# Halo-window attention with residual, then three convolutions, over image pairs

A Trainium2 kernel in raw Bass, and a series of changes to it. Each change is traced through the code, then its result is given.

The kernel walks image pairs in bands of eight rows. For each band the tensor engine forms scores of 8 x 8 patches against 10 x 10 halo keys, the scalar and vector engines run the softmax, and the result plus the input feeds three convolutions that lag one another. Each convolution works on four transformed streams along the width: matmuls fill banks of `conv_banks` and `side_banks`, the scalar engine copies one stream out, and the vector engine adds and subtracts to rebuild the outputs. SP loads bands, carries halo slots forward by DMA and stores results, while GPSIMD zeroes buffers and hands out starting credits. Counting semaphores such as `act_read`, `dve_read`, `tile_done` and `r_ready` order the five queues.

## The inputs

The reference program's inputs, by name, type and shape:

~~~text
x: float32 [8, 128, 128, 64]
L0_conv_Q_P: float32 [64, 64]
L0_conv_K_P: float32 [64, 64]
L0_conv_V_P: float32 [64, 64]
L0_conv_ff1_kernel: float32 [3, 3, 64, 64]
L0_conv_ff1_bias: float32 [64]
L0_conv_ff2_kernel: float32 [3, 3, 64, 128]
L0_conv_ff2_bias: float32 [128]
L0_conv_ff3_kernel: float32 [3, 3, 128, 64]
L0_conv_ff3_bias: float32 [64]
~~~

## The kernel

This version passes the check below. Parts that the changes do not touch are left out, as marked.

~~~python
from contextlib import ExitStack
import concourse.bass as bass
from concourse import mybir
import numpy as np
F32 = mybir.dt.float32
F32R = mybir.dt.float32r
BF16 = mybir.dt.bfloat16
ALU = mybir.AluOpType
ACT = mybir.ActivationFunctionType
AX_X = mybir.AxisListType.X
IMAGES, H, W, C = 8, 128, 128, 64
PAIRS = IMAGES // 2
BAND = 8
BANDS = H // BAND
STEPS = BANDS + 1
ALL_STEPS = PAIRS * STEPS
PATCH = 8
HALO = PATCH + 2
KEYS = HALO * HALO
PATCHES = W // PATCH
GROUP = 4
GROUPS = PATCHES // GROUP
HALF = PATCHES // 2
WP = W + 2
WT = W // 2
RP = BAND // 2
RUN = PAIRS * BANDS
LOADS = RUN + 1
FINAL = RUN + 1
FIRST = 0
DRAIN, LAST = BANDS, BANDS + 1
NEG = -3.0e38
FULL = slice(0, 128)
LOWER, UPPER = slice(0, C), slice(C, 128)
STREAMS = (2, 1, 0, 3)
PARTS = (slice(1, 3), slice(0, 4, 3))
CONV1, CONV3, ODD, EVEN = range(4)
FILLS = 12
ACT_READS, DVE_READS, RELUS = 5, 9, 3
# ... lines 40 to 43 left out
V, MIX, ASK = 1, 2, 3
# ... lines 45 to 54 left out
def build(nc, x_bands, x_keys, qt2, kt, vbd, w1, w2, w3, b1, b2, b3, window, eye, eye16, out):
    with ExitStack() as ctx:
        def sb(name, shape, dt):
            return ctx.enter_context(nc.sbuf_tensor(name, shape, dt))
        def pb(name, shape):
            return ctx.enter_context(nc.psum_tensor(name, shape, F32))
        def sem(name):
            return ctx.enter_context(nc.semaphore(name))
# ... lines 63 to 100 left out
        dul = sb("dul", [128, RP + 1, 4, 2, WT], F32R)
        dodd = sb("dodd", [128, RP + 2, 4, 2, WT], F32)
        deven = sb("deven", [128, RP + 1, 4, 2, WT], F32)
        xc_of, xs_of = [xc], [xs]
        for t, lo in ((deven, 1), (dodd, 2)):
            flat = t[:, lo:lo + RP].rearrange("c s m i w -> c (s m i w)")
            xc_of.append(flat[:, 0:HALO * WP].rearrange("c (r w) -> c r w", w=WP))
            xs_of.append(flat[:, HALO * WP:HALO * WP + BAND * W // 2].rearrange("c (r w) -> c r w", w=W // 2))
        d_new = {CONV1: du, ODD: dodd[:, 2:RP + 2], EVEN: deven[:, 1:RP + 1]}
        at = 0
        raws = []
        for slots in (2, 2, 4, 4):
            n = slots * 3 * 128
            raws.append(work[:, at:at + n].rearrange("c (s t n) -> c s t n", s=slots, t=3))
            at += n
        half1 = work[:, at:at + 512].rearrange("c (i s n) -> c i s n", i=2, s=2)
        half2, half3 = (work[:, at + n:at + n + 512].rearrange("c (s n) -> c s n", s=4) for n in (512, 1024))
        w2_mid = dodd[:].rearrange("c s m i w -> c (s m i w)")[:, 0:1024].rearrange("c (m s n) -> c m s n", m=2, s=4)
        conv_banks = pb("conv_banks", [128, 4, 512])
        side_banks = pb("side_banks", [128, 4, 512])
        near_banks, far_banks = side_banks[:, 0:2], side_banks[:, 2:4]
        r_banks, first_banks = conv_banks[:, 2:4], conv_banks[:, 0:2]
        score_banks = (far_banks, near_banks)
        def conv2_bank(which, j):
            return conv_banks[:, bank_of(which, j)] if j < 2 else side_banks[:, 2 * (which == EVEN) + j % 2]
        const_in = sem("const_in")
        w1_in = sem("w1_in")
        w2_in = sem("w2_in")
        w3_in = sem("w3_in")
        w1_stage = [sem(f"w1{i}_stage") for i in range(2)]
        w2_stage = sem("w2_stage")
        w3_stage = sem("w3_stage")
        w1_ready = sem("w1_ready")
        w2_ready = sem("w2_ready")
        w3_ready = sem("w3_ready")
# ... lines 136 to 178 left out
        def schedule(eng, step):
# ... lines 180 to 190 left out
            for n, att in enumerate((ASK, MIX, V, 0)):
                G = RUN - 4 + n
# ... lines 193 to 224 left out
        def split_weights(engine, wait, raw, wh, wl, mid, stage):
# ... lines 226 to 232 left out
            return last
        def whole_weights(engine, wait, raw, wf, half, stage):
            g0, g1, g2 = (raw[:, :, t] for t in range(3))
            engine.tensor_tensor(half, g0, g2, ALU.add).then_inc(stage, 1)
            wait(stage, 1)
            engine.tensor_tensor(wf[:, 1], half, g1, ALU.add)
            engine.tensor_tensor(wf[:, 2], half, g1, ALU.subtract).then_inc(stage, 1)
            wait(stage, 2)
            engine.tensor_copy(wf[:, 0], g0)
            engine.tensor_scalar(wf[:, 3], g2, -1.0, None, ALU.mult)
            return engine.tensor_scalar(wf[:, 1:3], wf[:, 1:3], 0.5, None, ALU.mult)
        @block.sync
        def _(sp):
            def load_xc(b, xc=xc, xc_in=xc_in):
                sp.dma_start(xc[:], x_bands[b]).then_inc(xc_in, 16)
            def load_xs(b, xs=xs, xs_in=xs_in):
                for rows, image in ((LOWER, UPPER), (UPPER, LOWER)):
                    sp.dma_start(xs[rows], x_bands[b][image, 1:1 + BAND, 1 + W // 2:1 + W]).then_inc(xs_in, 16)
            def load_xk(b, xk=xk, xk_in=xk_in):
                sp.dma_start(xk[:], x_keys[b]).then_inc(xk_in, 16)
            def load_xr(b):
                for i in range(2):
                    for odd, rows in ((i, LOWER), (1 - i, UPPER)):
                        sp.dma_start(xr[rows, :, i],
                                     x_bands[b][i * C:i * C + C, 1 + odd:1 + BAND:2, 1:1 + W]).then_inc(xr_in, 16)
            def keep(to, at, par, lo):
                for i, rows, image in ((0, FULL, FULL), (1, LOWER, UPPER), (1, UPPER, LOWER)):
                    sp.dma_start(kept[rows, to, at:at + 2, i],
                                 tf[image, par, lo:lo + 2, i, 1:1 + W]).then_inc(carried, 16)
            def keep_first(to, par):
                keep(to, 2, par, 0)
            def keep_last(to, par):
                keep(to, 0, par, 2)
            load_xc(0)
            load_xs(0)
            sp.dma_start(raws[0], w1).then_inc(w1_in, 16)
            for rows, other in ((LOWER, UPPER), (UPPER, LOWER)):
                sp.dma_start(raws[1][rows], w1[other]).then_inc(w1_in, 16)
            load_xk(0, first_xk, first_xk_in)
            sp.wait_ge(pool_zeroed, 1)
            load_xs(1, xs_of[1], early_in[0])
            load_xc(1, xc_of[1], early_in[0])
            load_xr(0)
            load_xs(2, xs_of[2], early_in[1])
            load_xc(2, xc_of[2], early_in[1])
            load_xk(1)
            sp.dma_start(raws[2], w2).then_inc(w2_in, 16)
            sp.dma_start(raws[3], w3).then_inc(w3_in, 16)
            sp.wait_ge(scores_done, 8)
            load_xs(3)
            load_xc(3)
            sp.wait_ge(t_ready, 1)
            load_xr(1)
            keep_first(1, 0)
            sp.wait_ge(mixed, 4)
            load_xk(2)
            slots = out.rearrange("c g s i w -> c (g s) i w")
            def store(G, p, k):
                lo, hi = pairs3(k)
                sp.wait_ge(out_ready, G + 1)
                first = (G + p) * RP
                if k == 1:
                    to = slots[:, bass.ds(first - RP, 12)].rearrange("c (n s) i w -> c n s i w", s=6)[:, :, 0:2]
                    sp.dma_start(to, sums[CONV3].rearrange("c (n s) i w -> c n s i w", n=2)).then_inc(sent, 16)
                else:
                    sp.dma_start(slots[:, bass.ds(first, hi - lo)], sums[CONV3][:, lo:hi]).then_inc(sent, 16)
            def step(G, p, k, b, par, att):
                if att >= V:
                    sp.wait_ge(t_ready, b + 1)
                    load_xr(b + 1)
                if att >= ASK:
                    sp.wait_ge(scores_done, b * 8 + 24)
                    load_xs(b + 3)
                    load_xc(b + 3)
                sp.wait_ge(conv1_done, G * 8 + 8)
                sp.dma_start(dt[:, 0:1], dt[:, RP:RP + 1]).then_inc(t_kept, 16)
                if att >= MIX:
                    sp.wait_ge(mixed, b * 2 + 4)
                    load_xk(b + 2)
                sp.wait_ge(tile_done, filled(G, CONV3, 3))
                sp.dma_start(dodd[:, 0:2], dodd[:, RP:RP + 2]).then_inc(v_kept, 16)
                sp.dma_start(deven[:, 0:1], deven[:, RP:RP + 1]).then_inc(v_kept, 16)
                if p is not None:
                    store(G, p, k)
                else:
                    sp.wait_ge(out_ready, G + 1)
                if k != DRAIN:
                    keep_last(k % 2, k % 2)
                if att >= V:
                    keep_first(k % 2, par)
                sp.wait_ge(tile_done, filled(G, EVEN, 3))
                for t in (duh, dul):
                    sp.dma_start(t[:, 0:1].bitcast(F32), t[:, RP:RP + 1].bitcast(F32)).then_inc(u_kept, 16)
# ... lines 326 to 337 left out
        def _(pe):
            def await_r(b):
                pe.wait_ge(xc_in, b * 16 - 16)
                pe.wait_ge(xs_in, b * 32 - 32)
            def r_product(b, xc=xc, xs=xs):
                near, far = xc[:, 1:1 + BAND, 1:65], xs[:]
                for n, band, done, swap in ((0, near, r_done[0], False), (1, far, r_done[1], True)):
                    for rows in (LOWER, UPPER):
                        to = (UPPER if rows is LOWER else LOWER) if swap else rows
                        bank = r_banks[to, n].rearrange("c (a r s) -> c a r s", r=PATCH, s=PATCH)
                        nc.tensor.matmul(bank, qk[rows],
                                         band[rows].rearrange("c r (a s) -> c a r s", s=PATCH),
                                         start=True, stop=True).then_inc(done, 1)
# ... lines 351 to 358 left out
            def scores(b, half, xc=xc):
                for a in range(GROUP):
                    for n, swap in ((0, False), (1, True)):
                        patch = half * HALF + n * GROUP + a
                        for rows in (LOWER, UPPER):
# ... lines 364 to 367 left out
                            if a == GROUP - 1:
                                mm.then_inc(scores_done, 1)
            def turn(b, half):
                for a in range(HALF):
                    for n, rows in enumerate((LOWER, UPPER)):
                        last = nc.tensor.transpose(score_banks[half][0:KEYS, n, a * C:(a + 1) * C],
                                                   prob[rows, 2 * half + a // GROUP, a % GROUP], eye_sb[rows, rows])
                        if a == HALF - 1:
                            last.then_inc(turned, 1)
            def mix(b, half, banks=far_banks, xk=xk):
                if half == 0 and b is not FIRST:
                    pe.wait_ge(xk_in, b * 16)
                pe.wait_ge(probt_ready, b * 2 + (half + 1))
                for a in range(HALF):
                    patch = half * HALF + a
                    for i, image in enumerate((LOWER, UPPER)):
                        last = nc.tensor.matmul(banks[image, half, a * C:(a + 1) * C], xk[:, patch, image],
                                                probt[:, half, i if a < GROUP else 1 - i, a], start=True, stop=True)
                last.then_inc(mixed, 1)
            def v_product(b, banks=near_banks):
                moving = y[:].rearrange("c a (r s) -> c a r s", s=PATCH)
                for odd in range(2):
                    for i, image in ((1, UPPER), (0, LOWER)):
                        to = UPPER if odd != i else LOWER
                        bank = banks[to, i].rearrange("c (a r s) -> c a r s", r=RP, s=PATCH)
                        mm = nc.tensor.matmul(bank, v_sb[image, image], moving[image, :, odd::2], start=True, stop=True)
                        mm.then_inc(v_done, 1)
            def tap1(k, i, m, n, rows, o, s, start, stop):
                lo, hi = pairs1(k)
                if k == 0 and rows is not FULL:
                    lo = 1
                bank = conv_banks[:, i if m in (1, 2) else 2 + i]
                mm = nc.tensor.matmul(bank[(LOWER, UPPER)[o], n * 256 + lo * 64:n * 256 + hi * 64],
                                      w1f[i][rows, m, s, o * C:o * C + C], dt[rows, lo + s:hi + s, m, i],
                                      start=start, stop=stop)
                if stop:
                    mm.then_inc(conv1_done, 1)
            def wholes(k, outer, first, ahead=None):
                for i in range(2):
                    for n, m in enumerate((0, 3) if outer else (2, 1)):
                        if ahead and n == i == 1:
                            ahead()
                        for o in ((0,) if k == DRAIN else (0, 1)):
                            tap1(k, i, m, n, FULL, o, o, first and n == 0, n == 1 and (k == DRAIN or not first))
            def quarters(k, outer, first):
                for n, m in enumerate((0, 3) if outer else (2, 1)):
                    for i, rows, o in ((0, LOWER, 0), (0, UPPER, 1), (1, UPPER, 0), (1, LOWER, 1)):
                        if o == 1 or k != DRAIN:
                            tap1(k, i, m, n, rows, o, 1 - o, n == 0 and (first or k == DRAIN), n == 1 and not first)
            def conv3_tile(G, k, j, ahead=None):
                if j == 0:
                    pe.wait_ge(dve_read, middle_read(RUN, EVEN) if G is FINAL else middle_read(G, CONV1, image=0))
                elif j == 1 and G is not FINAL:
                    pe.wait_ge(dve_read, middle_read(G, CONV1))
                elif j == 2 and G is not FINAL:
                    pe.wait_ge(dve_read, outer_read(G, CONV1))
                lo, hi = pairs3(k)
                m, part = STREAMS[j], j // 2
# ... lines 426 to 458 left out
            def begin2(G, k, j, b, att):
                if j == 0:
                    pe.wait_ge(act_read, act_reads(G, CONV3))
                    pe.wait_ge(dve_read, middle_read(G, CONV3))
                    pe.wait_ge(du_high, G * 2 + 1)
                elif j == 1:
                    pe.wait_ge(dve_read, outer_read(G, CONV3))
                elif j == 2:
                    if att == ASK:
# ... lines 468 to 477 left out
            def go_on2(G, k, j, ahead=None):
# ... lines 479 to 485 left out
                odd.then_inc(half_done, 1)
            def end2(G, k, j, ahead=None):
                pe.wait_ge(half_done, G * 8 + (2 * j + 2))
                for n, (w, d) in enumerate(((w2h, duh), (w2l, duh), (w2h, dul))):
                    if ahead and n == 2:
                        ahead()
                    odd = tap2(k, ODD, j, LOWER, 1, w, d, False, n == 2)
                    even = tap2(k, EVEN, j, UPPER, 0, w, d, False, n == 2)
                odd.then_inc(tile_done, 1)
                even.then_inc(tile_done, 1)
            pe.wait_ge(qk_in, 32)
            nc.tensor.matmul(near_banks[:, 0, 0:C], qt_sb[:], kt_sb[:], start=True, stop=True).then_inc(qk_done, 1)
            pe.wait_ge(qk_ready, 1)
            pe.wait_ge(xc_in, 16)
            pe.wait_ge(xs_in, 32)
            def masked_scores(b):
                for half in range(2):
                    masks(half)
                    scores(b, half, xc_of[b])
            def turns(b):
                for half in range(2):
                    pe.wait_ge(prob_ready, b * 2 + (half + 1))
                    turn(b, half)
            r_product(0)
            pe.wait_ge(const_in, 16 * 7)
            pe.wait_ge(r_ready, 2)
            masked_scores(0)
            pe.wait_ge(early_in[0], 48)
            r_product(1, xc_of[1], xs_of[1])
            turns(0)
            pe.wait_ge(first_xk_in, 16)
            mix(FIRST, 0, first_banks, first_xk)
            mix(FIRST, 1, first_banks, first_xk)
            pe.wait_ge(probt_ready, 2)
            pe.wait_ge(r_ready, 4)
            masked_scores(1)
            pe.wait_ge(y_ready, 2)
            v_product(0, first_banks)
            pe.wait_ge(early_in[1], 48)
            r_product(2, xc_of[2], xs_of[2])
            turns(1)
            pe.wait_ge(probt_ready, 4)
            pe.wait_ge(r_ready, 6)
            masked_scores(2)
            pe.wait_ge(t_ready, 1)
            mix(1, 0, first_banks)
            mix(1, 1, first_banks)
            pe.wait_ge(w1_ready, 1)
            pe.wait_ge(dt_done, 2)
            pe.wait_ge(y_ready, 4)
            await_r(3)
            def await_next(G, b, att):
                if G is not RUN:
                    pe.wait_ge(dve_read, middle_read(G, EVEN))
                    if att:
                        pe.wait_ge(dt_done, b * 2 + 2)
                    else:
                        pe.wait_ge(t_kept, G * 16 + 32)
                    if att == ASK:
                        await_r(b + 3)
            def await_v(G, b, att):
                if att:
                    pe.wait_ge(dve_read, outer_read(G, EVEN, 1))
                    pe.wait_ge(y_ready, b * 2 + 2)
                if att == ASK:
# ... lines 551 to 558 left out
                if att == ASK:
                    masks(0)
                    scores(b + 2, 0)
                    pe.wait_ge(t_ready, b + 1)
                    pe.sem_inc(phase_begun)
                    masks(1)
                    scores(b + 2, 1)
            def first_step(b):
                G, k = FIRST, 0
                r_product(b + 2)
                wholes(k, False, True)
                quarters(k, False, False)
                pe.wait_ge(r_ready, b * 2 + 6)
                wholes(k, True, True)
                quarters(k, True, False)
                pe.wait_ge(w2_ready, 1)
                for _ in range(4):
                    pe.sem_inc(tile_done)
                turns(2)
                pe.wait_ge(probt_ready, 6)
                values_and_scores(b, ASK)
                for j in range(2):
                    begin2(G, k, j, b, ASK)
                    go_on2(G, k, j)
                for j in range(2):
                    end2(G, k, j)
                pe.wait_ge(exp_done, b * GROUPS + (2 * GROUPS + 2))
                mix(b + 1, 0)
                mix(b + 1, 1)
                pe.wait_ge(y_ready, b * 2 + 4)
                turns(b + 2)
                for j in (2, 3):
                    begin2(G, k, j, b, ASK)
                    go_on2(G, k, j)
                pe.wait_ge(w3_ready, 1)
                end2(G, k, 2)
                end2(G, k, 3, lambda: await_next(G, b, ASK))
            def step(G, k, b, att):
                if att == ASK:
                    r_product(b + 2)
                if k in (0, DRAIN):
                    wholes(k, False, True, lambda: await_v(G, b, att))
                    quarters(k, False, False)
                    values_and_scores(b, att)
                    wholes(k, True, True)
                    quarters(k, True, False)
                else:
                    quarters(k, False, True)
                    if att:
                        pe.wait_ge(dve_read, outer_read(G, ODD, 1))
                        pe.wait_ge(y_ready, b * 2 + 2)
                        pe.sem_inc(phase_begun)
                        v_product(b)
                    if att == ASK:
                        pe.wait_ge(dve_read, outer_read(G, EVEN, 1))
                        pe.wait_ge(r_ready, b * 2 + 5)
                        pe.sem_inc(phase_begun)
# ... lines 616 to 650 left out
                end2(G, k, 2)
                end2(G, k, 3, lambda: await_next(G, b, att))
            def pair(g0, last=False):
                step(g0 + 1, 1, g0 + 2, ASK)
# ... lines 655 to 667 left out
        def _(act):
            def exps(b, g):
                act.wait_ge(max_done, b * 2 + (g // 2 + 1))
                for a in range(GROUP):
                    last = nc.scalar.activation(prob[:, g, a], score_banks[g // 2][:, g % 2, a * KEYS:(a + 1) * KEYS],
                                                ACT.Exp, bias=negmax[:, g, a:a + 1],
                                                accum_out=expsum[:, g, a:a + 1])
                last.then_inc(exp_done, 1)
# ... lines 676 to 679 left out
            def keep_r(b, half):
                act.wait_ge(r_done[half], b * 2 + 2)
                nc.scalar.copy(rq[:, half * HALF:half * HALF + HALF],
                               r_banks[:, half].rearrange("c (a n) -> c a n", n=C)).then_inc(r_ready, 1)
            def keep_turned(b, half):
                act.wait_ge(turned, b * 4 + (2 * half + 2))
                nc.scalar.copy(probt[:, half],
                               score_banks[half][0:KEYS].rearrange("n i (a q) -> n i a q", q=C)).then_inc(probt_ready, 1)
            def keep_u2(G, k, i):
                lo, hi = pairs1(k)
                act.wait_ge(conv1_done, half1_done(G, k, i))
                if i == 0:
                    act.wait_ge(dve_read, middle_read(G, ODD, 1))
                nc.scalar.copy(m2_sb[:, 0, lo:hi, i],
                               conv_banks[:, i, lo * 64:hi * 64].rearrange("c (s w) -> c s w",
                                                                           w=WT)).then_inc(act_read, 1)
            def keep_m2(G, k, which):
                lo, hi = pairs(which, k)
                act.wait_ge(tile_done, filled(G, which, 0))
                if which == CONV3:
                    act.wait_ge(dve_read, middle_read(RUN, EVEN) if G is FINAL else middle_read(G, EVEN, 1))
                else:
                    act.wait_ge(dve_read, middle_read(G, CONV1 if which == ODD else CONV3))
                bank = (conv_banks[:, 0] if which == CONV3 else conv2_bank(which, 0)).rearrange("c (s i w) -> c s i w",
                                                                                                i=2, w=WT)
                nc.scalar.copy(m2_sb[:, which % 2, lo:hi], bank[:, lo:hi]).then_inc(act_read, 1)
            def relu_conv1(G, k):
                act.wait_ge(dve_read, outer_read(G, CONV1))
                act.wait_ge(d_done[CONV1], parts(G, 1, 1))
                lo, hi = pairs1(k)
                to = relued[CONV1]
                rows = LOWER if k == DRAIN else FULL
                if k == DRAIN:
                    nc.scalar.copy(to[UPPER, 0, :, 1:1 + W], zeros[UPPER, 0])
                nc.scalar.activation(
                    to[rows, lo:hi, :, 1:1 + W].rearrange("c s i (w n) -> c n s i w", n=2),
                    sums1[rows, :, lo:hi], ACT.Relu, bias=bias[rows, 0:1]).then_inc(relu_done, 1)
            def relu_conv2(G, k, which, behind=0):
                act.wait_ge(dve_read, outer_read(G, which, behind))
                act.wait_ge(d_done[which], parts(G, 1, 1 + behind))
                lo, hi = pairs2(k)
                to = relued[which]
                if k == DRAIN and which == EVEN:
                    nc.scalar.copy(to[:, 1, :, 1:1 + W], zeros[:, 0])
                nc.scalar.activation(to[:, lo:hi, :, 1:1 + W], sums[which][:, lo:hi], ACT.Relu,
                                     bias=bias[:, 1:2]).then_inc(relu_done, 1)
            def u_high(G, k, part):
                act.wait_ge(d_done[CONV1], parts(G, part))
                if part == 0:
                    act.wait_ge(u_kept, G * 32 + 32)
                streams, n = PARTS[part], new_slots(CONV1, k)
                nc.scalar.copy(duh[:, 1:n + 1, streams], du[:, 0:n, streams]).then_inc(du_high, 1)
            for dst, src in ((qt_sb, qt2), (kt_sb, kt)):
                act.dma_start(dst[:], src).then_inc(qk_in, 16)
            for dst, src in ((window_sb, window), (eye16_sb, eye16), (eye_sb, eye), (v_sb, vbd)):
                act.dma_start(dst[:], src).then_inc(const_in, 16)
            for i, src in enumerate((b1, b2, b3)):
                act.dma_start(bias[:, i:i + 1], src).then_inc(const_in, 16)
            act.wait_ge(zeroed, 1)
            nc.scalar.copy(expinv[:, 0], expsum[:, 0])
            def halves(keep, b, *banks):
                for half in range(2):
                    keep(b, half, *banks)
            def attend(b):
                for g in range(GROUPS):
                    exps(b, g)
            halves(keep_r, 0)
            attend(0)
            halves(keep_r, 1)
            halves(keep_turned, 0)
            halves(keep_y, 0, first_banks)
            attend(1)
            halves(keep_r, 2)
            halves(keep_turned, 1)
            exps(2, 0)
            exps(2, 1)
            halves(keep_y, 1, first_banks)
            halves(keep_r, 3)
            exps(2, 2)
            exps(2, 3)
            act.wait_ge(pool_zeroed, 1)
            act.wait_ge(const_in, 16 * 7)
            def first_step(G, k, b):
                keep_u2(G, k, 0)
                keep_u2(G, k, 1)
                halves(keep_turned, b + 1)
                relu_conv1(G, k)
                keep_m2(G, k, CONV3)
                u_high(G, k, 0)
                attend(b + 2)
                halves(keep_y, b + 1)
                u_high(G, k, 1)
                halves(keep_turned, b + 2)
                keep_m2(G, k, ODD)
                keep_m2(G, k, EVEN)
            def step(G, p, k, b, par, att):
                if p is None:
                    return first_step(G, k, b)
                if att == ASK:
                    keep_r(b + 2, 0)
                    keep_r(b + 2, 1)
                relu_conv2(G, None, ODD, 1)
                relu_conv2(G, None, EVEN, 1)
                keep_u2(G, k, 0)
                keep_u2(G, k, 1)
                if att == ASK:
                    exps(b + 2, 0)
                relu_conv1(G, k)
                if att == ASK:
                    exps(b + 2, 1)
                keep_m2(G, k, CONV3)
                if att == ASK:
                    exps(b + 2, 2)
                u_high(G, k, 0)
                if att == ASK:
                    exps(b + 2, 3)
                if att >= MIX:
                    keep_y(b + 1, 0)
                    keep_y(b + 1, 1)
                u_high(G, k, 1)
                if att == ASK:
                    keep_turned(b + 2, 0)
                    keep_turned(b + 2, 1)
                keep_m2(G, k, ODD)
                keep_m2(G, k, EVEN)
                if k == DRAIN:
                    relu_conv2(G, k, ODD)
                    relu_conv2(G, k, EVEN)
# ... lines 808 to 810 left out
        def _(dve):
            def max_scores(b, half):
                dve.wait_ge(scores_done, b * 8 + (4 * half + 4))
                nc.vector.tensor_reduce(negmax[:, 2 * half:2 * half + 2],
                                        score_banks[half][:, :, 0:GROUP * KEYS].rearrange("q g (a n) -> q g a n", n=KEYS),
                                        AX_X, ALU.max, negate=True).then_inc(max_done, 1)
            def scale(b, half):
                groups = slice(2 * half, 2 * half + 2)
                dve.wait_ge(exp_done, b * GROUPS + (2 * half + 2))
                nc.vector.reciprocal(expinv[:, groups], expsum[:, groups]).then_inc(inv_done, 1)
                dve.wait_ge(inv_done, b * 2 + (half + 1))
                p = prob[:, groups].rearrange("q g a n -> q (g a) n")
                inv = expinv[:, groups].rearrange("q g (a o) -> q (g a) o", o=1).broadcast_to([128, HALF, KEYS])
                nc.vector.tensor_tensor(p, p, inv, ALU.mult).then_inc(prob_ready, 1)
            def add_x(k, b, par, banks=near_banks):
                dve.wait_ge(v_done, b * 4 + 4)
                dve.wait_ge(xr_in, b * 64 + 64)
                if k is not None:
                    dve.wait_ge(carried, carries(k, b))
                for i in (1, 0):
                    o = tf[:, par, :, i, 1:1 + W].rearrange("c r (a s) -> c r a s", s=PATCH)
                    v = banks[:, i].rearrange("c (a r s) -> c r a s", r=RP, s=PATCH)
                    x = xr[:, :, i].rearrange("c r (a s) -> c r a s", s=PATCH)
                    last = nc.vector.tensor_tensor(o, v, x, ALU.add)
                last.then_inc(t_ready, 1)
            def finish(G, k, b):
                lo, hi = pairs3(k)
                dve.wait_ge(dve_read, outer_read(G, CONV3))
# ... lines 839 to 851 left out
            def t_inputs(G, b, par, part):
                if part == 0:
                    dve.wait_ge(t_ready, b + 1)
                    if G is not None:
                        dve.wait_ge(t_kept, G * 16 + 32)
                    else:
                        dve.wait_ge(pool_zeroed, 1)
                transform(dt[:, 1:RP + 1], tf[:, par], RP, part, dt_done)
            def u_low(G, k, part):
                dve.wait_ge(du_high, G * 2 + (part + 1))
                streams, n = PARTS[part], new_slots(CONV1, k)
                nc.vector.tensor_tensor(dul[:, 1:n + 1, streams], du[:, 0:n, streams],
                                        duh[:, 1:n + 1, streams].bitcast(F32), ALU.subtract).then_inc(du_low, 1)
            def middle(G, k, which):
                lo, hi = pairs(which, k)
                bank = (conv_banks[:, 1] if which == CONV3 else conv2_bank(which, 1)).rearrange("c (s i w) -> c s i w",
                                                                                                i=2, w=WT)
                m1, m2 = bank[:, lo:hi], m2_sb[:, which % 2, lo:hi]
                left, right = (sums[which][:, lo:hi, :, n::2] for n in range(2))
                dve.wait_ge(act_read, act_reads(G, which))
                dve.wait_ge(tile_done, filled(G, which, 1))
                if which == CONV3:
                    dve.wait_ge(sent, G * 16 + 16)
                if which == CONV3:
                    nc.vector.scalar_tensor_tensor(left, m1, bias[:, 2:3], m2, ALU.add, ALU.add)
                    nc.vector.scalar_tensor_tensor(right, m1, bias[:, 2:3], m2, ALU.add,
                                                   ALU.subtract).then_inc(dve_read, 1)
                else:
                    nc.vector.tensor_tensor(left, m1, m2, ALU.add)
                    nc.vector.tensor_tensor(right, m1, m2, ALU.subtract).then_inc(dve_read, 1)
            def middle1(G, k, i):
                lo, hi = pairs1(k)
                m1 = conv_banks[:, i, 256 + lo * 64:256 + hi * 64].rearrange("c (s w) -> c s w", w=WT)
                m2 = m2_sb[:, 0, lo:hi, i]
                dve.wait_ge(act_read, act_reads(G, CONV1, image=i))
                dve.wait_ge(conv1_done, half1_done(G, k, i))
                nc.vector.tensor_tensor(sums1[:, 0, lo:hi, i], m1, m2, ALU.add)
                nc.vector.tensor_tensor(sums1[:, 1, lo:hi, i], m1, m2, ALU.subtract).then_inc(dve_read, 1)
            def outer1(G, k):
                dve.wait_ge(conv1_done, G * 8 + 8)
                dve.wait_ge(dve_read, middle_read(G, CONV1))
                if k != DRAIN:
                    m03 = conv_banks[:, 2:4].rearrange("c i (s w) -> c s i w", w=WT)
                    both = sums1.rearrange("c n s i w -> c (n s) i w")
                    nc.vector.tensor_tensor(both, m03, both, ALU.add).then_inc(dve_read, 1)
                else:
                    lo, hi = pairs1(k)
                    for n in range(2):
                        m = conv_banks[:, 2:4, n * 256 + lo * 64:n * 256 + hi * 64]
                        last = nc.vector.tensor_tensor(sums1[:, n, lo:hi], m.rearrange("c i (s w) -> c s i w", w=WT),
                                                       sums1[:, n, lo:hi], ALU.add)
                    last.then_inc(dve_read, 1)
            def outer3(G, k):
                lo, hi = pairs3(k)
                dve.wait_ge(tile_done, filled(G, CONV3, 3))
                dve.wait_ge(dve_read, middle_read(G, CONV3))
                for n in range(2):
                    m = conv_banks[:, bank_of(CONV3, 2 + n)].rearrange("c (s i w) -> c s i w", i=2, w=WT)[:, lo:hi]
                    o = sums[CONV3][:, lo:hi, :, n::2]
                    last = nc.vector.tensor_tensor(o, m, o, ALU.add)
                last.then_inc(dve_read, 1)
            def outer(G, k, which, behind=0):
                lo, hi = pairs(which, k)
                m03 = side_banks[:, 2 * (which == EVEN):2 * (which == EVEN) + 2, lo * 128:hi * 128]
                both = sums[which][:, lo:hi].rearrange("c s i (w n) -> c n (s i w)", n=2)
                dve.wait_ge(tile_done, filled(G, which, 3) if not behind else G * FILLS + (fill_of(which, 3) + 1 - FILLS))
                dve.wait_ge(dve_read, middle_read(G, which, behind))
                nc.vector.tensor_tensor(both, m03, both, ALU.add).then_inc(dve_read, 1)
            def inputs(G, k, which, part, behind=0):
                if part == 0:
                    dve.wait_ge(relu_done, relus(G, which, behind))
                    if which != CONV1:
                        dve.wait_ge(v_kept, G * 32 + (32 - 32 * behind))
                transform(d_new[which], relued[which], new_slots(which, k), part, d_done[which])
            for c in (0, WP - 1):
                for t in relued.values():
                    nc.vector.memset(t[:, :, :, c:c + 1], 0.0)
                for i in range(2):
                    nc.vector.memset(tf[:, i, :, :, c:c + 1], 0.0)
            nc.vector.memset(expsum[:], 0.0).then_inc(zeroed, 1)
            dve.wait_ge(qk_done, 1)
            nc.vector.tensor_copy(qk[:], near_banks[:, 0, 0:C]).then_inc(qk_ready, 1)
            def maxima(b):
                max_scores(b, 0)
                max_scores(b, 1)
            def scalings(b):
                scale(b, 0)
                scale(b, 1)
            maxima(0)
            dve.wait_ge(w1_in, 48)
            whole_weights(nc.vector, dve.wait_ge, raws[0], w1f[0], half1[:, 0], w1_stage[0])
            scalings(0)
            whole_weights(nc.vector, dve.wait_ge, raws[1], w1f[1], half1[:, 1], w1_stage[1]).then_inc(w1_ready, 1)
            maxima(1)
            dve.wait_ge(pool_zeroed, 1)
            add_x(None, 0, 0, first_banks)
            for part in range(2):
                t_inputs(None, 0, 0, part)
            scalings(1)
            dve.wait_ge(w2_in, 16)
            combine_weights(nc.vector, dve.wait_ge, raws[2], w2_mid, half2, w2_stage)
            maxima(2)
            split_weights(nc.vector, dve.wait_ge, raws[2], w2h, w2l, w2_mid, w2_stage).then_inc(w2_ready, 1)
            scalings(2)
            def first_step(G, k, b, par):
                middle1(G, k, 0)
                middle1(G, k, 1)
                outer1(G, k)
                dve.wait_ge(w3_ready, 1)
                inputs(G, k, CONV1, 0)
                add_x(k, b, par)
                maxima(b + 2)
                inputs(G, k, CONV1, 1)
                middle(G, k, CONV3)
                outer3(G, k)
                u_low(G, k, 0)
                finish(G, k, b)
                scalings(b + 2)
                t_inputs(G, b, par, 0)
                t_inputs(G, b, par, 1)
                u_low(G, k, 1)
                middle(G, k, ODD)
                middle(G, k, EVEN)
            def step(G, p, k, b, par, att):
                if p is None:
                    return first_step(G, k, b, par)
                outer(G, None, ODD, 1)
                outer(G, None, EVEN, 1)
                if att == ASK:
                    add_x(k, b, par)
                    inputs(G, None, ODD, 0, 1)
                    inputs(G, None, ODD, 1, 1)
                    inputs(G, None, EVEN, 0, 1)
                    middle1(G, k, 0)
                    middle1(G, k, 1)
                    max_scores(b + 2, 0)
                else:
                    inputs(G, None, ODD, 0, 1)
                    inputs(G, None, EVEN, 0, 1)
                    middle1(G, k, 0)
                    middle1(G, k, 1)
                    if att:
                        add_x(k, b, par)
                    inputs(G, None, ODD, 1, 1)
                outer1(G, k)
                if att == ASK:
                    max_scores(b + 2, 1)
                inputs(G, None, EVEN, 1, 1)
                inputs(G, k, CONV1, 0)
                inputs(G, k, CONV1, 1)
                middle(G, k, CONV3)
                if att == ASK:
                    scale(b + 2, 0)
                u_low(G, k, 0)
                if att == ASK:
                    scale(b + 2, 1)
                outer3(G, k)
                u_low(G, k, 1)
                finish(G, k, b)
                if att:
                    t_inputs(G, b, par, 0)
                    t_inputs(G, b, par, 1)
                middle(G, k, ODD)
                middle(G, k, EVEN)
                if k == DRAIN:
                    for which in (ODD, EVEN):
                        outer(G, k, which)
                    for which in (ODD, EVEN):
                        for part in range(2):
                            inputs(G, k, which, part)
# ... lines 1022 to 1024 left out
            finish(FINAL, LAST, FINAL)
        @block.gpsimd
        def _(pool):
            nc.gpsimd.memset(zeros[:], 0.0)
            nc.gpsimd.memset(zeros16[:], 0.0)
            nc.gpsimd.memset(kept[:, 0], 0.0)
            nc.gpsimd.memset(kept[:, 1, 0:2], 0.0)
            for t in (dt[:, 0:1], duh[:, 0:1].bitcast(F32), dul[:, 0:1].bitcast(F32)):
                nc.gpsimd.memset(t, 0.0)
            for t in (dodd, deven):
                nc.gpsimd.memset(t[:], 0.0)
            for i, (credit, n) in enumerate((
                    (act_read, ACT_READS), (dve_read, DVE_READS), (d_done[CONV1], 2), (d_done[ODD], 2),
                    (d_done[EVEN], 2), (sent, 32), (t_kept, 16), (u_kept, 32), (pool_zeroed, 1))):
                nc.gpsimd.memset(credits[:, i:i + 1], 0.0).then_inc(credit, n)
            pool.wait_ge(w3_in, 16)
            whole_weights(nc.gpsimd, pool.wait_ge, raws[3], w3f, half3, w3_stage).then_inc(w3_ready, 1)
def kernel(**inputs):
    import concourse.bacc as bacc
    from concourse.bass_utils import run_bass_kernel_spmd
    given = {n.removeprefix("L0_conv_"): np.asarray(a) for n, a in inputs.items()}
    f32 = np.float32
    padded = np.zeros((PAIRS, 2, H + 2, WP, C), f32)
    padded[:, :, 1:-1, 1:-1] = given["x"].reshape(2, PAIRS, H, W, C).swapaxes(0, 1)
    x_bands = np.zeros((LOADS, 128, HALO, WP), f32)
    x_keys = np.zeros((LOADS, HALO, HALO, PATCHES, 2, C), f32)
# ... lines 1051 to 1102 left out
    for name, a in data.items():
        arrays[name] = np.ascontiguousarray(a)
        args.append(nc.dram_tensor(name, a.shape, mybir.dt.from_np(a.dtype), kind="ExternalInput").ap())
    out = nc.dram_tensor("out", (128, ALL_STEPS + 1, RP, 2, W), F32, kind="ExternalOutput").ap()
# ... lines 1107 to 1111 left out
~~~

## The check

Each version is built for the chip and then run in the instruction-level simulator with its race detector on. The run must end, and the outputs must be finite and agree with the reference within bounds. A version can fail by a data race (a PSUM bank conflict among them), a semaphore race, a deadlock, NaN or inf, wrong values, a read of memory that it has not written, or a refusal by the build. The simulator fills memory that was never written with NaN and refuses most reads of bytes that still belong to an earlier tile.

## Change 1, to the kernel above

~~~diff
--- before.py
+++ after.py
@@ -123,6 +123,7 @@
         score_banks = (far_banks, near_banks)
         def conv2_bank(which, j):
             return conv_banks[:, bank_of(which, j)] if j < 2 else side_banks[:, 2 * (which == EVEN) + j % 2]
+        mask_in = sem("mask_in")
         const_in = sem("const_in")
         w1_in = sem("w1_in")
         w2_in = sem("w2_in")
@@ -265,18 +266,17 @@
                 keep(to, 0, par, 2)
             load_xc(0)
             load_xs(0)
+            load_xc(1, xc_of[1], early_in[0])
+            load_xs(1, xs_of[1], early_in[0])
             sp.dma_start(raws[0], w1).then_inc(w1_in, 16)
             for rows, other in ((LOWER, UPPER), (UPPER, LOWER)):
                 sp.dma_start(raws[1][rows], w1[other]).then_inc(w1_in, 16)
             load_xk(0, first_xk, first_xk_in)
-            sp.wait_ge(pool_zeroed, 1)
-            load_xs(1, xs_of[1], early_in[0])
-            load_xc(1, xc_of[1], early_in[0])
+            load_xc(2, xc_of[2], early_in[1])
+            load_xs(2, xs_of[2], early_in[1])
             load_xr(0)
-            load_xs(2, xs_of[2], early_in[1])
-            load_xc(2, xc_of[2], early_in[1])
+            sp.dma_start(raws[2], w2).then_inc(w2_in, 16)
             load_xk(1)
-            sp.dma_start(raws[2], w2).then_inc(w2_in, 16)
             sp.dma_start(raws[3], w3).then_inc(w3_in, 16)
             sp.wait_ge(scores_done, 8)
             load_xs(3)
@@ -507,11 +507,12 @@
                     pe.wait_ge(prob_ready, b * 2 + (half + 1))
                     turn(b, half)
             r_product(0)
-            pe.wait_ge(const_in, 16 * 7)
+            pe.wait_ge(mask_in, 32)
             pe.wait_ge(r_ready, 2)
             masked_scores(0)
             pe.wait_ge(early_in[0], 48)
             r_product(1, xc_of[1], xs_of[1])
+            pe.wait_ge(const_in, 16 * 5)
             turns(0)
             pe.wait_ge(first_xk_in, 16)
             mix(FIRST, 0, first_banks, first_xk)
@@ -530,10 +531,11 @@
             pe.wait_ge(t_ready, 1)
             mix(1, 0, first_banks)
             mix(1, 1, first_banks)
+            await_r(3)
+            r_product(3)
             pe.wait_ge(w1_ready, 1)
             pe.wait_ge(dt_done, 2)
             pe.wait_ge(y_ready, 4)
-            await_r(3)
             def await_next(G, b, att):
                 if G is not RUN:
                     pe.wait_ge(dve_read, middle_read(G, EVEN))
@@ -565,7 +567,6 @@
                     scores(b + 2, 1)
             def first_step(b):
                 G, k = FIRST, 0
-                r_product(b + 2)
                 wholes(k, False, True)
                 quarters(k, False, False)
                 pe.wait_ge(r_ready, b * 2 + 6)
@@ -731,7 +732,9 @@
                 nc.scalar.copy(duh[:, 1:n + 1, streams], du[:, 0:n, streams]).then_inc(du_high, 1)
             for dst, src in ((qt_sb, qt2), (kt_sb, kt)):
                 act.dma_start(dst[:], src).then_inc(qk_in, 16)
-            for dst, src in ((window_sb, window), (eye16_sb, eye16), (eye_sb, eye), (v_sb, vbd)):
+            for dst, src in ((window_sb, window), (eye16_sb, eye16)):
+                act.dma_start(dst[:], src).then_inc(mask_in, 16)
+            for dst, src in ((eye_sb, eye), (v_sb, vbd)):
                 act.dma_start(dst[:], src).then_inc(const_in, 16)
             for i, src in enumerate((b1, b2, b3)):
                 act.dma_start(bias[:, i:i + 1], src).then_inc(const_in, 16)
@@ -758,13 +761,13 @@
             exps(2, 2)
             exps(2, 3)
             act.wait_ge(pool_zeroed, 1)
-            act.wait_ge(const_in, 16 * 7)
+            act.wait_ge(const_in, 16 * 5)
             def first_step(G, k, b):
                 keep_u2(G, k, 0)
                 keep_u2(G, k, 1)
                 halves(keep_turned, b + 1)
                 relu_conv1(G, k)
-                keep_m2(G, k, CONV3)
+                act.sem_inc(act_read)
                 u_high(G, k, 0)
                 attend(b + 2)
                 halves(keep_y, b + 1)
@@ -953,22 +956,24 @@
             maxima(2)
             split_weights(nc.vector, dve.wait_ge, raws[2], w2h, w2l, w2_mid, w2_stage).then_inc(w2_ready, 1)
             scalings(2)
+            dve.wait_ge(w3_in, 16)
+            whole_weights(nc.vector, dve.wait_ge, raws[3], w3f, half3, w3_stage).then_inc(w3_ready, 1)
             def first_step(G, k, b, par):
                 middle1(G, k, 0)
                 middle1(G, k, 1)
                 outer1(G, k)
-                dve.wait_ge(w3_ready, 1)
+                dve.wait_ge(dve_read, outer_read(G, CONV1))
+                for _ in range(2):
+                    dve.sem_inc(dve_read)
+                dve.sem_inc(out_ready)
                 inputs(G, k, CONV1, 0)
                 add_x(k, b, par)
+                u_low(G, k, 0)
                 maxima(b + 2)
                 inputs(G, k, CONV1, 1)
-                middle(G, k, CONV3)
-                outer3(G, k)
-                u_low(G, k, 0)
-                finish(G, k, b)
-                scalings(b + 2)
                 t_inputs(G, b, par, 0)
                 t_inputs(G, b, par, 1)
+                scalings(b + 2)
                 u_low(G, k, 1)
                 middle(G, k, ODD)
                 middle(G, k, EVEN)
@@ -986,10 +991,14 @@
                     middle1(G, k, 1)
                     max_scores(b + 2, 0)
                 else:
+                    if k == DRAIN:
+                        middle1(G, k, 0)
+                        middle1(G, k, 1)
                     inputs(G, None, ODD, 0, 1)
                     inputs(G, None, EVEN, 0, 1)
-                    middle1(G, k, 0)
-                    middle1(G, k, 1)
+                    if k != DRAIN:
+                        middle1(G, k, 0)
+                        middle1(G, k, 1)
                     if att:
                         add_x(k, b, par)
                     inputs(G, None, ODD, 1, 1)
@@ -1031,14 +1040,13 @@
             nc.gpsimd.memset(kept[:, 1, 0:2], 0.0)
             for t in (dt[:, 0:1], duh[:, 0:1].bitcast(F32), dul[:, 0:1].bitcast(F32)):
                 nc.gpsimd.memset(t, 0.0)
-            for t in (dodd, deven):
-                nc.gpsimd.memset(t[:], 0.0)
+            for t, lo in ((deven, 1), (dodd, 2)):
+                tail = t[:, lo:lo + RP].rearrange("c s m i w -> c (s m i w)")[:, HALO * WP + BAND * W // 2:]
+                nc.gpsimd.memset(tail, 0.0)
             for i, (credit, n) in enumerate((
                     (act_read, ACT_READS), (dve_read, DVE_READS), (d_done[CONV1], 2), (d_done[ODD], 2),
                     (d_done[EVEN], 2), (sent, 32), (t_kept, 16), (u_kept, 32), (pool_zeroed, 1))):
                 nc.gpsimd.memset(credits[:, i:i + 1], 0.0).then_inc(credit, n)
-            pool.wait_ge(w3_in, 16)
-            whole_weights(nc.gpsimd, pool.wait_ge, raws[3], w3f, half3, w3_stage).then_inc(w3_ready, 1)
 def kernel(**inputs):
     import concourse.bacc as bacc
     from concourse.bass_utils import run_bass_kernel_spmd
~~~

The change reorders the opening loads, splits `mask_in` from `const_in`, moves `w3` preparation to the vector engine, narrows the `dodd`/`deven` memsets to tails, and replaces first-step CONV3 work with plain increments. Two things are to be checked: whether every element of `dodd` and `deven` is written before it is read, and whether the increments of `act_read`, `dve_read` and `out_ready` release no waiter early.

A slot of `dodd` or `deven` is 4 x 2 x 64 = 512 elements, four slots 2048. In `deven` slots 1 to 4, `load_xc` writes 10 x 130 = 1300, `load_xs` the next 512 and the `tail` memset the last 236; `dodd` slots 2 to 5 get the same from band 2. These ranges are disjoint. The first `v_kept` copies read `dodd` slots 4 and 5 and `deven` slot 4 and fill the halo slots. They wait for `tile_done`, raised by the tensor engine behind both `early_in` waits and `dt_done`, which the vector engine reaches past `pool_zeroed`. That `first_step` calls no `conv3_tile`, so writes come first.

`act_read` has 5 credits, and two `keep_u2` make 7. `act.sem_inc(act_read)` stands behind `relu_conv1`'s wait for `outer1`, which needs both `middle1`, each needing its `keep_u2`. `dve_read` goes from 9 to 12 through `middle1` twice and `outer1`; the new wait holds the increments to 13 and 14 until then, when conv1's banks are read. `out_ready` 1 releases `keep_last`; this step calls no `finish`, and `p` is `None`, so no store follows.

Verdict: it passes the check.

Result: the version passed the check.

## Change 2, on top of change 1

This one passes the check and is taken as given; a later change starts from it.

~~~diff
--- before.py
+++ after.py
@@ -107,14 +107,11 @@
             xc_of.append(flat[:, 0:HALO * WP].rearrange("c (r w) -> c r w", w=WP))
             xs_of.append(flat[:, HALO * WP:HALO * WP + BAND * W // 2].rearrange("c (r w) -> c r w", w=W // 2))
         d_new = {CONV1: du, ODD: dodd[:, 2:RP + 2], EVEN: deven[:, 1:RP + 1]}
-        at = 0
         raws = []
-        for slots in (2, 2, 4, 4):
-            n = slots * 3 * 128
-            raws.append(work[:, at:at + n].rearrange("c (s t n) -> c s t n", s=slots, t=3))
-            at += n
-        half1 = work[:, at:at + 512].rearrange("c (i s n) -> c i s n", i=2, s=2)
-        half2, half3 = (work[:, at + n:at + n + 512].rearrange("c (s n) -> c s n", s=4) for n in (512, 1024))
+        for at, n in ((0, 2), (768, 2), (3072, 4), (1536, 4)):
+            raws.append(work[:, at:at + n * 384].rearrange("c (s t n) -> c s t n", s=n, t=3))
+        half1 = work[:, 4608:5120].rearrange("c (i s n) -> c i s n", i=2, s=2)
+        half2, half3 = (work[:, at:at + 512].rearrange("c (s n) -> c s n", s=4) for at in (5120, 1024))
         w2_mid = dodd[:].rearrange("c s m i w -> c (s m i w)")[:, 0:1024].rearrange("c (m s n) -> c m s n", m=2, s=4)
         conv_banks = pb("conv_banks", [128, 4, 512])
         side_banks = pb("side_banks", [128, 4, 512])
@@ -394,12 +391,14 @@
                         mm.then_inc(v_done, 1)
             def tap1(k, i, m, n, rows, o, s, start, stop):
                 lo, hi = pairs1(k)
-                if k == 0 and rows is not FULL:
-                    lo = 1
+                spans = [(lo, hi)]
+                if k == 0:
+                    spans = [(1, hi)] if rows is not FULL else [(lo, hi)] if start else [(0, 1), (1, hi)]
                 bank = conv_banks[:, i if m in (1, 2) else 2 + i]
-                mm = nc.tensor.matmul(bank[(LOWER, UPPER)[o], n * 256 + lo * 64:n * 256 + hi * 64],
-                                      w1f[i][rows, m, s, o * C:o * C + C], dt[rows, lo + s:hi + s, m, i],
-                                      start=start, stop=stop)
+                for lo, hi in spans:
+                    mm = nc.tensor.matmul(bank[(LOWER, UPPER)[o], n * 256 + lo * 64:n * 256 + hi * 64],
+                                          w1f[i][rows, m, s, o * C:o * C + C], dt[rows, lo + s:hi + s, m, i],
+                                          start=start, stop=stop and hi == spans[-1][1])
                 if stop:
                     mm.then_inc(conv1_done, 1)
             def wholes(k, outer, first, ahead=None):
@@ -515,15 +514,15 @@
             pe.wait_ge(const_in, 16 * 5)
             turns(0)
             pe.wait_ge(first_xk_in, 16)
-            mix(FIRST, 0, first_banks, first_xk)
-            mix(FIRST, 1, first_banks, first_xk)
             pe.wait_ge(probt_ready, 2)
             pe.wait_ge(r_ready, 4)
             masked_scores(1)
+            mix(FIRST, 0, first_banks, first_xk)
+            mix(FIRST, 1, first_banks, first_xk)
+            pe.wait_ge(early_in[1], 48)
+            r_product(2, xc_of[2], xs_of[2])
             pe.wait_ge(y_ready, 2)
             v_product(0, first_banks)
-            pe.wait_ge(early_in[1], 48)
-            r_product(2, xc_of[2], xs_of[2])
             turns(1)
             pe.wait_ge(probt_ready, 4)
             pe.wait_ge(r_ready, 6)
@@ -591,13 +590,13 @@
                 for j in (2, 3):
                     begin2(G, k, j, b, ASK)
                     go_on2(G, k, j)
+                end2(G, k, 2)
                 pe.wait_ge(w3_ready, 1)
-                end2(G, k, 2)
                 end2(G, k, 3, lambda: await_next(G, b, ASK))
             def step(G, k, b, att):
                 if att == ASK:
                     r_product(b + 2)
-                if k in (0, DRAIN):
+                if k == DRAIN:
                     wholes(k, False, True, lambda: await_v(G, b, att))
                     quarters(k, False, False)
                     values_and_scores(b, att)
@@ -750,8 +749,8 @@
             attend(0)
             halves(keep_r, 1)
             halves(keep_turned, 0)
+            attend(1)
             halves(keep_y, 0, first_banks)
-            attend(1)
             halves(keep_r, 2)
             halves(keep_turned, 1)
             exps(2, 0)
@@ -767,7 +766,7 @@
                 keep_u2(G, k, 1)
                 halves(keep_turned, b + 1)
                 relu_conv1(G, k)
-                act.sem_inc(act_read)
+                keep_m2(G, k, CONV3)
                 u_high(G, k, 0)
                 attend(b + 2)
                 halves(keep_y, b + 1)
@@ -946,18 +945,16 @@
             scalings(0)
             whole_weights(nc.vector, dve.wait_ge, raws[1], w1f[1], half1[:, 1], w1_stage[1]).then_inc(w1_ready, 1)
             maxima(1)
+            scalings(1)
             dve.wait_ge(pool_zeroed, 1)
             add_x(None, 0, 0, first_banks)
             for part in range(2):
                 t_inputs(None, 0, 0, part)
-            scalings(1)
             dve.wait_ge(w2_in, 16)
             combine_weights(nc.vector, dve.wait_ge, raws[2], w2_mid, half2, w2_stage)
             maxima(2)
             split_weights(nc.vector, dve.wait_ge, raws[2], w2h, w2l, w2_mid, w2_stage).then_inc(w2_ready, 1)
             scalings(2)
-            dve.wait_ge(w3_in, 16)
-            whole_weights(nc.vector, dve.wait_ge, raws[3], w3f, half3, w3_stage).then_inc(w3_ready, 1)
             def first_step(G, k, b, par):
                 middle1(G, k, 0)
                 middle1(G, k, 1)
@@ -966,15 +963,19 @@
                 for _ in range(2):
                     dve.sem_inc(dve_read)
                 dve.sem_inc(out_ready)
+                add_x(k, b, par)
                 inputs(G, k, CONV1, 0)
-                add_x(k, b, par)
+                max_scores(b + 2, 0)
                 u_low(G, k, 0)
-                maxima(b + 2)
+                max_scores(b + 2, 1)
                 inputs(G, k, CONV1, 1)
+                scalings(b + 2)
+                u_low(G, k, 1)
+                dve.wait_ge(w3_in, 16)
+                whole_weights(nc.vector, dve.wait_ge, raws[3], w3f, half3, w3_stage).then_inc(w3_ready, 1)
                 t_inputs(G, b, par, 0)
                 t_inputs(G, b, par, 1)
-                scalings(b + 2)
-                u_low(G, k, 1)
+                dve.wait_ge(w3_ready, 1)
                 middle(G, k, ODD)
                 middle(G, k, EVEN)
             def step(G, p, k, b, par, att):
@@ -991,10 +992,10 @@
                     middle1(G, k, 1)
                     max_scores(b + 2, 0)
                 else:
+                    inputs(G, None, ODD, 0, 1)
                     if k == DRAIN:
                         middle1(G, k, 0)
                         middle1(G, k, 1)
-                    inputs(G, None, ODD, 0, 1)
                     inputs(G, None, EVEN, 0, 1)
                     if k != DRAIN:
                         middle1(G, k, 0)
~~~

## Change 3, on top of change 1

~~~diff
--- before.py
+++ after.py
@@ -1040,9 +1040,6 @@
             nc.gpsimd.memset(kept[:, 1, 0:2], 0.0)
             for t in (dt[:, 0:1], duh[:, 0:1].bitcast(F32), dul[:, 0:1].bitcast(F32)):
                 nc.gpsimd.memset(t, 0.0)
-            for t, lo in ((deven, 1), (dodd, 2)):
-                tail = t[:, lo:lo + RP].rearrange("c s m i w -> c (s m i w)")[:, HALO * WP + BAND * W // 2:]
-                nc.gpsimd.memset(tail, 0.0)
             for i, (credit, n) in enumerate((
                     (act_read, ACT_READS), (dve_read, DVE_READS), (d_done[CONV1], 2), (d_done[ODD], 2),
                     (d_done[EVEN], 2), (sent, 32), (t_kept, 16), (u_kept, 32), (pool_zeroed, 1))):
~~~

The change deletes the GPSIMD memsets that zero the tails of `deven` and `dodd` behind the early-loaded bands. Two things are to be checked: whether every element that the first `v_kept` copies read from `dodd` and `deven` has been written by then, and whether the halo slots those copies fill hold finite values wherever `conv3_tile` reads them.

SP's first step issues `sp.dma_start(dodd[:, 0:2], dodd[:, RP:RP + 2])` with RP = 4, which reads slots 4 and 5. A slot is 4 x 2 x 64 = 512 elements per partition, so, counted from slot 2, the copy reads elements 1024 to 2047. Band 2 lies there: `load_xc(2, ...)` fills 0 to 1299 and `load_xs(2, ...)` 1300 to 1811. Elements 1812 to 2047, 236 of them in slot 5, had the deleted memset as their writer.

The next writer of those slots is `inputs(G, None, ODD, 0, 1)` in the following step. For G = 1 it waits `v_kept` at 32, which this copy and its `deven` partner supply with 16 each. The copy therefore reads 236 elements per partition before anything has written them.

The halo inherits the gap: those elements land in `dodd` slot 1, where finite values are no longer assured. `deven[:, RP:RP + 1]` carries the same gap into `deven` slot 0, but SP issues that copy second, so the read of `dodd` is met first.

Verdict: it reads memory that it has not written, or goes out of bounds.

Result: the version read memory that it had not written, or went out of bounds.

~~~text
RuntimeError: Attempt to read data for sbuf tensor dodd (id: 44) accessed memory that's partially uninitialized
~~~

## Change 4, on top of change 1

~~~diff
--- before.py
+++ after.py
@@ -962,7 +962,6 @@
                 middle1(G, k, 0)
                 middle1(G, k, 1)
                 outer1(G, k)
-                dve.wait_ge(dve_read, outer_read(G, CONV1))
                 for _ in range(2):
                     dve.sem_inc(dve_read)
                 dve.sem_inc(out_ready)
~~~

The change removes the vector engine's wait on `dve_read` for `outer_read(G, CONV1)` between `outer1` and the plain increments in `first_step`. Two things are to be checked: whether `relu_conv1` can pass its `dve_read` wait only after `outer1` has finished writing `sums1`, and whether tensor-engine waits on `dve_read` admit new writes to `conv_banks` only after `outer1` has read them.

`dve_read` holds 9 credits when the first step begins. Two `middle1` calls bring it to 11; `outer1` waits for `middle_read(G, CONV1)` and its own `tensor_tensor` makes 12 on completion. The two `dve.sem_inc(dve_read)` now stand directly behind that instruction. They are sequencer instructions, and the Trainium skill, "PSUM — Partial Sum Buffer", states that the sequencer waits only until prior instructions are dispatched. They can fire while `outer1` is still adding.

From 11, one plain increment makes 12. `relu_conv1` waits for `outer_read(G, CONV1)`, the twelfth count, and then reads `sums1`, which `outer1` rewrites in place. Its other wait, on `d_done[CONV1]`, concerns `du` and not `sums1`. The scalar engine's wait can thus be met by `outer1` or by an increment that says nothing of it.

At `conv_banks` the tensor engine has a second guard: `begin2` at j == 0 also waits `du_high` at `G * 2 + 1`, which follows `inputs(G, k, CONV1, 0)`, behind `outer1` on the vector engine's strict FIFO. The scalar engine has no such guard, and its wait races.

Verdict: it fails with a semaphore race.

Result: the version failed with a semaphore race.

~~~text
SemaphoreRace: Activation (I-5758) waits for semaphore $143 dve_read >= 12, which can be met by DVE (I-6924) (incremented it to 10), DVE (I-6928) (incremented it to 11), DVE (I-6931) (incremented it to 12) and also by DVE (I-6924) (incremented it to 10), DVE (I-6928) (incremented it to 11), DVE (I-6932) (incremented it to 13): on hardware the wait may pass after either.
~~~

## Change 5, on top of change 2

~~~diff
--- before.py
+++ after.py
@@ -506,23 +506,22 @@
                     pe.wait_ge(prob_ready, b * 2 + (half + 1))
                     turn(b, half)
             r_product(0)
-            pe.wait_ge(mask_in, 32)
+            pe.wait_ge(const_in, 16 * 7)
             pe.wait_ge(r_ready, 2)
             masked_scores(0)
             pe.wait_ge(early_in[0], 48)
             r_product(1, xc_of[1], xs_of[1])
-            pe.wait_ge(const_in, 16 * 5)
             turns(0)
             pe.wait_ge(first_xk_in, 16)
+            mix(FIRST, 0, first_banks, first_xk)
+            mix(FIRST, 1, first_banks, first_xk)
             pe.wait_ge(probt_ready, 2)
             pe.wait_ge(r_ready, 4)
             masked_scores(1)
-            mix(FIRST, 0, first_banks, first_xk)
-            mix(FIRST, 1, first_banks, first_xk)
+            pe.wait_ge(y_ready, 2)
+            v_product(0, first_banks)
             pe.wait_ge(early_in[1], 48)
             r_product(2, xc_of[2], xs_of[2])
-            pe.wait_ge(y_ready, 2)
-            v_product(0, first_banks)
             turns(1)
             pe.wait_ge(probt_ready, 4)
             pe.wait_ge(r_ready, 6)
@@ -766,7 +765,7 @@
                 keep_u2(G, k, 1)
                 halves(keep_turned, b + 1)
                 relu_conv1(G, k)
-                keep_m2(G, k, CONV3)
+                act.sem_inc(act_read)
                 u_high(G, k, 0)
                 attend(b + 2)
                 halves(keep_y, b + 1)
@@ -781,9 +780,13 @@
                     keep_r(b + 2, 0)
                     keep_r(b + 2, 1)
                 relu_conv2(G, None, ODD, 1)
+                if k == DRAIN:
+                    keep_u2(G, k, 0)
+                    keep_u2(G, k, 1)
                 relu_conv2(G, None, EVEN, 1)
-                keep_u2(G, k, 0)
-                keep_u2(G, k, 1)
+                if k != DRAIN:
+                    keep_u2(G, k, 0)
+                    keep_u2(G, k, 1)
                 if att == ASK:
                     exps(b + 2, 0)
                 relu_conv1(G, k)
~~~

The change restores an earlier opening order and a `const_in` wait of `16 * 7` on the tensor engine, replaces first-step `keep_m2(G, k, CONV3)` with an increment, and moves `keep_u2` earlier at `DRAIN`. Two things are to be checked: whether `keep_u2` ahead of `relu_conv2` for EVEN closes no cycle of waits with the vector engine, and whether the DMAs counted on `const_in` reach that value.

At `DRAIN` the scalar engine runs `relu_conv2` for ODD, both `keep_u2`, then `relu_conv2` for EVEN. The vector engine, after `outer` for ODD and EVEN, runs `inputs(G, None, ODD, 0, 1)`, both `middle1`, then `inputs(G, None, EVEN, 0, 1)`. Each needs the scalar call in the same position, so these two lists close no cycle.

The scalar engine's loops count `window_sb` and `eye16_sb` on `mask_in`. On `const_in` they count `eye_sb`, `v_sb` and three `bias` columns: five DMAs of 16, which is 80. `pe.wait_ge(const_in, 16 * 7)` asks for 112.

The tensor engine meets that wait right behind `r_product(0)`, so `masked_scores(0)` is never issued and `scores_done` stays at 0. On the vector engine `max_scores(0, 0)` waits for 4 and raises no `max_done`. The scalar engine completes `keep_r` for band 0, since each `r_done` is 2, and stops in `exps(0, 0)` at `max_done` 1. SP stops at `scores_done` 8. All `const_in` DMAs are already issued, so these four queues stay parked.

Verdict: it deadlocks.

Result: the version deadlocked.

~~~text
DeadlockException: Deadlock detected!
simulate(): machine quiescent with 30 timeline(s) still parked — deadlock:
  core 0 I-5729: parked on DeviceAcquire { device: Engine { engine: Activation, component: WAIT_STAGE }, role: OTHER, parts: DeviceParts { mask: 65535, mode: 0 } }
  core 0 I-5729: parked on SemWait { wait: SyncWait { sync_type: semaphore, id: 129, ant_name: Some("max_done"), wait_mode: sem_ge_imm, wait_value: Some(1), wait_reg: None }, receive_overhead_ns: 8 }
  core 0 I-5730: parked on DeviceAcquire { device: Engine { engine: Activation, component: WAIT_STAGE }, role: OTHER, parts: DeviceParts { mask: 65535, mode: 0 } }
  core 0 I-5731: parked on DeviceAcquire { device: Engine { engine: Activation, component: WAIT_STAGE }, role: OTHER, parts: DeviceParts { mask: 65535, mode: 0 } }
[cut]
~~~
